# Setup row norms moved to a TensorE ones-column product over squared x_t, and the denominator and row-sum products kept wholly on TensorE

A Trainium2 kernel in raw Bass, reviewed for correctness before it was run.

## The reference

~~~python
import numpy as np
import jax
import jax.numpy as jnp
def _softmax(x, axis=-1):
    return jax.nn.softmax(x, axis=axis)
def _gelu(x):
    return jax.nn.gelu(x, approximate=True)
def _silu(x):
    return jax.nn.silu(x)
def _sigmoid(x):
    return jax.nn.sigmoid(x)
def _layernorm(x, axis=-1, eps=1e-05):
    m = jnp.mean(x, axis=axis, keepdims=True)
    v = jnp.var(x, axis=axis, keepdims=True)
    return (x - m) / jnp.sqrt(v + eps)
def _scatter_add(tgt, idx, src, axis=0):
    return tgt.at[idx].add(src)
def _segment_sum(src, seg, n):
    return jax.ops.segment_sum(src, seg, n)
kernel_name = 'mk_adj_resnorm_d2_adj_r2_3b35c4'
def setup_inputs(seed: int=0):
    np.random.seed(seed)
    _w = jnp.asarray
    def _rec_inputs():
        import jax
        import jax.numpy as jnp
        _gk = jax.random.key(seed)
        x = -6.503e-05 + 0.07158 * jax.random.normal(jax.random.fold_in(_gk, 1), (8192, 128), jnp.float32)
        _a = jax.random.bernoulli(jax.random.fold_in(_gk, 2), 0.000244141, (8192, 8192))
        _a = jnp.logical_or(_a, jnp.eye(8192, dtype=bool))
        _af = _a.astype(jnp.float32)
        _af = _af / jnp.maximum(_af.sum(-1, keepdims=True), 1.0)
        adj = _af
        return (x, adj)
    x, adj = _rec_inputs()
    def _L0_gnn_setup():
        import jax, jax.numpy as jnp
        import numpy as np
        EPS = 1e-05
        MIN_NORM = 1e-15
        def _norm(x):
            return jnp.maximum(jnp.linalg.norm(x, axis=-1, keepdims=True), MIN_NORM)
        def _artanh(x):
            return jnp.arctanh(jnp.clip(x, -1.0 + EPS, 1.0 - EPS))
        def expmap0(u):
            un = _norm(u)
            return jnp.tanh(un) * u / un
        def logmap0(y):
            yn = _norm(y)
            return _artanh(yn) * y / yn
        def mobius_matvec(W, x):
            mx = x @ W
            xn = _norm(x)
            mxn = _norm(mx)
            res = jnp.tanh(mxn / xn * _artanh(xn)) * mx / mxn
            zero = jnp.all(mx == 0.0, axis=-1, keepdims=True)
            return jnp.where(zero, 0.0, res)
        def mobius_scalar_mul(r, x):
            xn = _norm(x)
            return jnp.tanh(r * _artanh(xn)) * x / xn
        def _clamp_abs(x, eps=1e-10):
            return jnp.where(x >= 0.0, jnp.maximum(x, eps), jnp.minimum(x, -eps))
        key = jax.random.key(seed)
        k1, k2, k3 = jax.random.split(key, 3)
        N, D_IN, D_OUT = (4096, 128, 128)
        AVG_DEG = 64.0
        v = 0.1 * jax.random.normal(k1, (N, D_IN), dtype=jnp.float32)
        X = expmap0(v)
        mask = (jax.random.uniform(k2, (N, N)) < AVG_DEG / N).astype(jnp.float32)
        mask = mask + jnp.eye(N, dtype=jnp.float32)
        A_hat = mask / mask.sum(-1, keepdims=True)
        W = jax.random.uniform(k3, (D_IN, D_OUT), dtype=jnp.float32)
        return {'X': X, 'A_hat': A_hat, 'W': W}
    _L0_gnn_all = _L0_gnn_setup()
    _L0_gnn_in = {k: v for k, v in _L0_gnn_all.items() if k in ('W',)}
    del _L0_gnn_all
    def _L1_gnn_setup():
        import jax, jax.numpy as jnp
        import numpy as np
        IN_DIM = 128
        OUT_DIM = 128
        N = 8192
        key = jax.random.key(seed)
        k_x, k_adj, k_w, k_b = jax.random.split(key, 4)
        x = jax.random.normal(k_x, (N, IN_DIM), dtype=jnp.float32)
        adj = jax.random.uniform(k_adj, (N, N), dtype=jnp.float32)
        bound = 1.0 / np.sqrt(2 * IN_DIM)
        W = jax.random.uniform(k_w, (OUT_DIM, 2 * IN_DIM), dtype=jnp.float32, minval=-bound, maxval=bound)
        b = jax.random.uniform(k_b, (OUT_DIM,), dtype=jnp.float32, minval=-bound, maxval=bound)
        return {'x': x, 'adj': adj, 'W': W, 'b': b}
    _L1_gnn_all = _L1_gnn_setup()
    _L1_gnn_in = {k: v for k, v in _L1_gnn_all.items() if k in ('W', 'b')}
    del _L1_gnn_all
    return {'x': x, 'adj': adj, 'L0_gnn_W': _L0_gnn_in['W'], 'L1_gnn_W': _L1_gnn_in['W'], 'L1_gnn_b': _L1_gnn_in['b']}
def reference(x, adj, L0_gnn_W, L1_gnn_W, L1_gnn_b):
    import jax
    import jax.numpy as jnp
    def _L0_gnn_ref(X, A_hat, W):
        import jax, jax.numpy as jnp
        import numpy as np
        EPS = 1e-05
        MIN_NORM = 1e-15
        def _norm(x):
            return jnp.maximum(jnp.linalg.norm(x, axis=-1, keepdims=True), MIN_NORM)
        def _artanh(x):
            return jnp.arctanh(jnp.clip(x, -1.0 + EPS, 1.0 - EPS))
        def expmap0(u):
            un = _norm(u)
            return jnp.tanh(un) * u / un
        def logmap0(y):
            yn = _norm(y)
            return _artanh(yn) * y / yn
        def mobius_matvec(W, x):
            mx = x @ W
            xn = _norm(x)
            mxn = _norm(mx)
            res = jnp.tanh(mxn / xn * _artanh(xn)) * mx / mxn
            zero = jnp.all(mx == 0.0, axis=-1, keepdims=True)
            return jnp.where(zero, 0.0, res)
        def mobius_scalar_mul(r, x):
            xn = _norm(x)
            return jnp.tanh(r * _artanh(xn)) * x / xn
        def _clamp_abs(x, eps=1e-10):
            return jnp.where(x >= 0.0, jnp.maximum(x, eps), jnp.minimum(x, -eps))
        XW = mobius_matvec(W, X)
        sq = jnp.sum(XW * XW, axis=-1, keepdims=True)
        gamma = 2.0 / jnp.maximum(1.0 - sq, EPS)
        nominator = A_hat @ (gamma * XW)
        denominator = _clamp_abs(A_hat @ (gamma - 1.0))
        two_mean = nominator / denominator
        m = mobius_scalar_mul(0.5, two_mean)
        r = A_hat.sum(-1, keepdims=True)
        AXW = mobius_scalar_mul(r, m)
        return expmap0(jax.nn.relu(logmap0(AXW)))
    def _L1_gnn_ref(x, adj, W, b):
        import jax, jax.numpy as jnp
        import numpy as np
        IN_DIM = 128
        OUT_DIM = 128
        N = 8192
        h_N = jnp.matmul(adj, x)
        h_cat = jnp.concatenate([x, h_N], axis=-1)
        out = jnp.maximum(jnp.einsum('nd,od->no', h_cat, W) + b, 0.0)
        return out
    x = _layernorm(x + _L0_gnn_ref(x, adj, L0_gnn_W), axis=-1)
    x = _layernorm(x + _L1_gnn_ref(x, adj, L1_gnn_W, L1_gnn_b), axis=-1)
    return x
_drawn_inputs = setup_inputs
def setup_inputs(seed=0):
    import zlib
    import numpy as np
    out = dict(_drawn_inputs(seed))
    spreads = {}
    factors = {}
    for name, (base, spread) in spreads.items():
        noise = np.random.default_rng([zlib.crc32(name.encode()), seed]).standard_normal(out[name].shape)
        drawn = base * np.exp(spread * noise) if base else spread * noise
        out[name] = jnp.asarray(drawn.astype(out[name].dtype))
    for name, factor in factors.items():
        out[name] = (out[name] * factor).astype(out[name].dtype)
    return out
~~~

## The kernel before

This version passed the check below.

Parts that the change does not touch are left out, as marked.

~~~python
from contextlib import ExitStack
import numpy as np
import concourse.bass as bass
from concourse import mybir
F32 = mybir.dt.float32
F32R = mybir.dt.float32r
BF16 = mybir.dt.bfloat16
ALU = mybir.AluOpType
ACT = mybir.ActivationFunctionType
X_AXIS = mybir.AxisListType.X
P = 128
N = 8192
D = 128
BLOCK = 1024
NB = N // BLOCK
TPB = BLOCK // P
NT = N // P
GT = 2
GROUPS = TPB // GT
BANK = 512
HALVES = BLOCK // BANK
SPLIT_SLOTS = 2
PLAIN = (0, 2)
EXT_BY_DVE = (1, 3)
EXT_BY_DVE_BUSY = (1,)
EXT = 2
QUAD = 32
QUADS = P // QUAD
EPS = 1e-5
MIN_NORM_SQ = 1e-30
DEN_EPS = 1e-10
CLIP = float(np.float32(1.0) - np.float32(EPS))
ATANH_CLIP = float(np.arctanh(np.float64(np.float32(CLIP))))
SERIES_BELOW = 0.25
SERIES = [1.0 / 15, 1.0 / 13, 1.0 / 11, 1.0 / 9, 1.0 / 7, 1.0 / 5, 1.0 / 3]
CHUNK_TILES = BANK // P
CHUNKS = NT // CHUNK_TILES
SLICES = NT // TPB
QUARTERS = 4
def build(nc, adj_t, x, x_t, w0, w1_t, bias, out):
    with ExitStack() as ctx:
        def sb(name, shape, dt=F32):
            return ctx.enter_context(nc.sbuf_tensor(name, shape, dt))
        def ps(name, shape):
            return ctx.enter_context(nc.psum_tensor(name, shape, F32))
        def sem(name):
            return ctx.enter_context(nc.semaphore(name))
        feats = sb("feats", [P, 2, NT, D])
        partial = sb("partial", [P, NB, BLOCK])
        raw = sb("raw", [P, GROUPS, GT, BLOCK])
        a_hi = sb("a_hi", [P, SPLIT_SLOTS, GT, BLOCK], F32R)
# ... lines 52 to 59 left out
        x_res = sb("x_res", [P, TPB, D])
        big_a = sb("big_a", [P, TPB, D])
        big_b = sb("big_b", [P, TPB, D])
        x1_t = sb("x1_t", [P, BLOCK])
        y_out = sb("y_out", [P, TPB, D])
        w0_sb = sb("w0_sb", [P, D])
        w1_sb = sb("w1_sb", [P, 2, D])
        bias_sb = sb("bias_sb", [1, D])
        ones_row = sb("ones_row", [1, P])
        ident = sb("ident", [P, P])
        columns = sb("columns", [P, EXT, EXT])
        add_quads = sb("add_quads", [P, EXT])
        zeros = sb("zeros", [P, P], BF16)
        ext_rows = sb("ext_rows", [P, TPB, EXT])
        halves = sb("halves", [P, TPB, 6])
        st = sb("st", [P, 20, TPB])
        st0 = sb("st0", [P, 12, NT])
        x_rows = feats[:, 1]
        ext_acc = (x1_t[:], y_out[:].rearrange("p t d -> p (t d)"))
        x_cols = partial[:].rearrange("p a b -> p (a b)")
        p_l0 = ps("p_l0", [P, BLOCK])
        p_ext = ps("p_ext", [P, BLOCK])
        p_l1 = ps("p_l1", [P, BLOCK])
        p_misc = ps("p_misc", [P, BLOCK])
        banks = [t[:, h * BANK:(h + 1) * BANK] for t in (p_l0, p_ext, p_l1, p_misc) for h in range(HALVES)]
        misc_rows = p_misc[:].rearrange("p (t d) -> p t d", d=D)
        ident_zeroed = sem("ident_zeroed")
        ident_ready = sem("ident_ready")
        consts_ready = sem("consts_ready")
        add_quads_ready = sem("add_quads_ready")
        weights_landed = sem("weights_landed")
        linear_weights_landed = sem("linear_weights_landed")
        x_rows_landed = [sem(f"x_rows_landed{q}") for q in range(QUARTERS)]
        x_cols_landed = [sem(f"x_cols_landed{q}") for q in range(QUARTERS)]
        x_squared = sem("x_squared")
        x_sq_summed = sem("x_sq_summed")
        mx_sq_summed = sem("mx_sq_summed")
        mx_ready = sem("mx_ready")
        mx_copied = sem("mx_copied")
        setup_ratio = sem("setup_ratio")
        setup_norms_sq = sem("setup_norms_sq")
        setup_norms = sem("setup_norms")
        setup_log = sem("setup_log")
# ... lines 103 to 151 left out
        def wide(stat, width=D):
            return stat.unsqueeze(2).to_broadcast([P, stat.shape[1], width])
        def fused(result, a, scalar, b, op_a, op_b):
            return nc.vector.scalar_tensor_tensor(out=result, in0=a, scalar=scalar, in1=b, op0=op_a, op1=op_b)
        def artanh(dve, steps, c, ratio_out, ratio_sem):
            num, den = ratio_out
            steps.done(dve, nc.vector.tensor_scalar(den, c, -1.0, 1.0, ALU.mult, ALU.add))
            steps.done(dve, nc.vector.reciprocal(den, den))
            fused(num, c, 1.0, den, ALU.add, ALU.mult).then_inc(ratio_sem, 1)
        def artanh_end(dve, steps, c, log, t1, t2, result):
            steps.done(dve, nc.vector.tensor_tensor(t1, c, c, ALU.mult))
# ... lines 163 to 169 left out
        def refine_root(dve, steps, square, root, t):
            steps.done(dve, nc.vector.reciprocal(t, root))
            steps.done(dve, fused(t, t, 0.5, square, ALU.mult, ALU.mult))
            steps.done(dve, fused(root, root, 0.5, t, ALU.mult, ALU.add))
        def moments(dve, steps, rows, mean, var, var_sem):
            for t in range(TPB):
                last = nc.vector.bn_stats(halves[:, t], rows[:, t])
# ... lines 177 to 183 left out
            steps.done(dve, nc.vector.tensor_tensor(var, deviations, gap, ALU.add))
            nc.vector.tensor_scalar(var, var, 1.0 / D, EPS, ALU.mult, ALU.add).then_inc(var_sem, 1)
        def normalize(dve, steps, rows, mean, var, std, t1, tile):
            refine_root(dve, steps, var, std, t1)
            steps.done(dve, nc.vector.reciprocal(t1, std))
# ... lines 189 to 192 left out
        def down(top, k):
            return k * -1 + top
        def visit_1a(i, j):
            return i * (2 * NB - 2) + j * 2
        def visit_1b(i, j):
            return i * (2 * NB - 2) + j * 2 + 2 * NB
        def visit_2a(j):
            return j * 2 + 2 * NB * NB
        def visit_2b(u, v):
            return u * (u + 1) + v * 2 + 2 * NB * (NB + 1)
        def acc_2(s):
            return (p_l1, p_l0)[s % 2]
        block = ctx.enter_context(nc.Block())
        @block.sync
        def _(sp):
            x_view = x.rearrange("(t p) d -> p t d", p=P)
            sp.dma_start(w0_sb[:], w0).then_inc(weights_landed, 16)
            for q in range(QUARTERS):
                cols = slice(q * (N // QUARTERS), (q + 1) * (N // QUARTERS))
                tiles = slice(q * (NT // QUARTERS), (q + 1) * (NT // QUARTERS))
                sp.dma_start(x_cols[:, cols], x_t[:, cols]).then_inc(x_cols_landed[q], 16)
                sp.dma_start(x_rows[:, tiles], x_view[:, tiles]).then_inc(x_rows_landed[q], 16)
            sp.dma_start(w1_sb[:], w1_t.rearrange("(c p) o -> p c o", p=P)).then_inc(linear_weights_landed, 16)
            sp.dma_start(bias_sb[:], bias).then_inc(linear_weights_landed, 16)
            def load(i, j, n2, after_layer0=True):
                for g in range(GROUPS):
                    if after_layer0:
                        sp.wait_ge(ext_taken, n2 * (GROUPS // 2) + g + 1 - GROUPS)
                    elif g in PLAIN:
                        sp.wait_ge(split_slot_free, n2 * (GROUPS // 2) + g + 1 - GROUPS + SPLIT_SLOTS)
                    else:
                        sp.wait_ge(a_lo_ready, n2 * (TPB // 2) + GT * (g + 1) - TPB)
                    sp.dma_start(raw[:, g], adj_t[i, j, g]).then_inc(raw_landed[g], 16)
            for g in range(GROUPS):
                sp.dma_start(raw[:, g], adj_t[0, 0, g]).then_inc(raw_landed[g], 16)
            with sp.Fori(1, NB) as j:
                load(0, j, visit_1a(0, j))
# ... lines 230 to 237 left out
            with sp.Fori(0, NB - 1) as u:
                with sp.Fori(0, u + 1) as v:
                    load(down(NB - 1, u), down(NB - 1, v), visit_2b(u, v), after_layer0=False)
        @block.gpsimd
        def _(pool):
            nc.gpsimd.memset(ident[:], 0.0).then_inc(ident_zeroed, 1)
            nc.gpsimd.memset(zeros[:], 0.0).then_inc(consts_ready, 1)
            nc.gpsimd.memset(ones_row[:], 1.0).then_inc(consts_ready, 1)
            pool.wait_ge(ident_zeroed, 1)
            nc.gpsimd.affine_select(out=ident[:], in_=ident[:], compare_op=ALU.not_equal, fill=1.0, base=0,
                                    pattern=[[-1, P]], channel_multiplier=1).then_inc(ident_ready, 1)
            for c in range(SLICES):
                if c % (SLICES // QUARTERS) == 0:
                    pool.wait_ge(x_rows_landed[c // (SLICES // QUARTERS)], 16)
                if c >= 2:
                    pool.wait_ge(x_sq_summed, c - 1)
                rows = x_rows[:, c * TPB:(c + 1) * TPB]
                nc.gpsimd.tensor_tensor((y_out, x_res)[c % 2][:], rows, rows, ALU.mult).then_inc(x_squared, 1)
            pool.wait_ge(x_sq_summed, SLICES)
            x_view = x.rearrange("(b t p) d -> b p t d", p=P, t=TPB)
            pool.dma_start(x_res[:], x_view[0]).then_inc(x_res_landed, 16)
            with pool.Fori(1, NB) as i:
                pool.wait_ge(x1_ready, i)
                pool.dma_start(x_res[:], x_view[i]).then_inc(x_res_landed, 16)
            y_view = out.rearrange("(b t p) d -> b p t d", p=P, t=TPB)
            def stage_x1(i):
                nc.gpsimd.tensor_copy(x_res[:], feats[:, 1, bass.ds(i * TPB, TPB)]).then_inc(x1_staged, 1)
            def store(rows, s):
                pool.wait_ge(y_ready, s + 1)
                pool.dma_start(y_view[rows], y_out[:]).then_inc(y_stored, 16)
                pool.wait_ge(y_stored, s * 16 + 16)
                pool.sem_inc(y_free, 1)
            pool.sem_inc(y_free, 1)
            pool.wait_ge(x1_ready, NB)
            stage_x1(0)
            pool.wait_ge(x1t_ready, 1)
            stage_x1(NB - 1)
            store(0, 0)
            with pool.Fori(1, NB - 1) as s:
                pool.wait_ge(x1t_ready, s + 1)
                stage_x1(down(NB - 1, s))
                store(down(NB, s), s)
            store(1, NB - 1)
            pool.wait_ge(y_stored, 16 * NB)
        @block.tensor
        def _(pe):
            pe.sem_inc(split_slot_free, SPLIT_SLOTS)
            pe.wait_ge(ident_ready, 1)
            pe.wait_ge(consts_ready, 2)
            pe.wait_ge(add_quads_ready, 1)
            pe.wait_ge(weights_landed, 16)
            for c in range(CHUNKS):
                if c % (CHUNKS // QUARTERS) == 0:
                    pe.wait_ge(x_cols_landed[c // (CHUNKS // QUARTERS)], 16)
                if c >= len(banks):
                    pe.wait_ge(mx_copied, c - len(banks) + 1)
                for t in range(CHUNK_TILES):
                    mm = pe.matmul(banks[c % len(banks)][:, t * D:(t + 1) * D],
                                   x_cols[:, (c * CHUNK_TILES + t) * P:(c * CHUNK_TILES + t + 1) * P],
                                   w0_sb[:], start=True, stop=True)
                mm.then_inc(mx_ready, 1)
            def products(acc, stationary, moving, start):
                for h in range(HALVES):
                    mm = pe.matmul(acc[:, h * BANK:(h + 1) * BANK], stationary,
                                   moving[:, h * BANK:(h + 1) * BANK],
                                   start=start, stop=False, skip_group_check=True)
                return mm
            def extra_products(g, first):
                for t in range(GT):
                    for h in range(HALVES):
                        rows = (t * HALVES + (h + g) % HALVES) * QUAD
                        mm = pe.matmul(p_ext[rows:rows + QUAD, h * BANK:(h + 1) * BANK], f_ext[:, g % SPLIT_SLOTS, t],
                                       raw[:, g, t, h * BANK:(h + 1) * BANK],
                                       start=first and g < HALVES, stop=False, skip_group_check=True)
                mm.then_inc(ext_taken, 1)
            def visit(n2, layer0, layer1, first0=False, first1=False, between=None, acc_l1=p_l1,
                      plain=(), by_dve=()):
                for g in range(GROUPS):
                    if between and g in between:
                        between[g]()
                    s = g % SPLIT_SLOTS
                    group = n2 * (GROUPS // 2) + g
                    if g in plain:
                        pe.wait_ge(f_hi_ready, group + 1)
                        pe.wait_ge(raw_landed[g], n2 * 8 + 16)
                        for t in range(GT):
                            mm = products(acc_l1, f_plain[:, PLAIN.index(g), t], raw[:, g, t],
                                          first1 and g == 0 and t == 0)
                        mm.then_inc(split_slot_free, 1)
                        continue
                    pe.wait_ge(f_ready, group * 2 + 2)
                    for t in range(GT):
                        pe.wait_ge(a_lo_ready, group * GT + (t + 1))
                        start = g == 0 and t == 0
                        hi, lo = a_hi[:, s, t], a_lo[:, s, t]
                        if layer0 and t == GT - 1 and g not in by_dve:
                            extra_products(g, first0)
                        if layer0:
                            products(p_l0, f_hi[:, s, 0, t], hi, first0 and start)
                            products(p_l0, f_hi[:, s, 0, t], lo, False)
                            mm = products(p_l0, f_lo[:, s, 0, t], hi, False)
                            if t == GT - 1 and g in by_dve:
                                mm.then_inc(ext_taken, 1)
                        if layer1:
                            products(acc_l1, f_hi[:, s, 1, t], hi, first1 and start)
                            products(acc_l1, f_hi[:, s, 1, t], lo, False)
                            mm = products(acc_l1, f_lo[:, s, 1, t], hi, False)
                    mm.then_inc(split_slot_free, 1)
            def close(acc=p_l0):
                pe.matmul(acc[:, 0:1], zeros[:, 0:P], zeros[:, 0:1], start=False, stop=False,
                          skip_group_check=True).then_inc(sums_ready, 1)
            def turn_rows(i):
                pe.wait_ge(l0_copied, i + 1)
                for t in range(TPB):
                    pe.transpose(misc_rows[:, t], sums_t[:, t * P:(t + 1) * P], ident[:])
                pe.wait_ge(ext_copied, i + 1)
            def turn_ext(i, bank):
                pe.wait_ge(partial_copied, i + 1)
                for t in range(TPB):
                    parts = [(ext_t, add_quads[:])]
                    if not isinstance(i, int) or i > 0:
                        parts += [(ext_acc[e], columns[:, e]) for e in range(EXT)]
                    for part, to_column in parts:
                        mm = pe.matmul(bank[:, t * EXT:(t + 1) * EXT], part[:, t * P:(t + 1) * P], to_column,
                                       start=part is ext_t, stop=part is parts[-1][0])
                mm.then_inc(rows_ready, 1)
            pe.wait_ge(mx_copied, CHUNKS)
            visit(0, True, False, first0=True)
            with pe.Fori(1, NB) as j:
                visit(visit_1a(0, j), True, False)
            close()
            turn_rows(0)
            visit(visit_1a(1, 1), True, False, first0=True, between={1: lambda: turn_ext(0, p_l1)})
            with pe.Fori(2, NB) as j:
                visit(visit_1a(1, j), True, False)
            visit(visit_1b(1, 0), True, True, first1=True, by_dve=EXT_BY_DVE)
            close()
            def known_columns(i):
                pe.wait_ge(ext_read, i)
                peeled = 1 if isinstance(i, int) and i == 2 else 2
                for j in range(peeled):
                    visit(visit_1b(i, j), True, True, first1=j == 0, by_dve=EXT_BY_DVE_BUSY)
                with pe.Fori(peeled, i) as j:
                    visit(visit_1b(i, j), True, True, by_dve=EXT_BY_DVE)
                close()
            def rows_1(i):
                turn_rows(i - 1)
                visit(visit_1a(i, i), True, False, first0=True, between={1: lambda: turn_ext(i - 1, p_l1)})
                if not isinstance(i, int) or i + 1 < NB:
                    with pe.Fori(i + 1, NB) as j:
                        visit(visit_1a(i, j), True, False)
                known_columns(i)
            rows_1(2)
            with pe.Fori(3, NB - 1) as i:
                rows_1(i)
            rows_1(NB - 1)
            def turn_x1(s):
                pe.wait_ge(x1_staged, s + 1)
                if isinstance(s, int) and s == 0:
                    pe.wait_ge(ext_read, NB)
                else:
                    pe.wait_ge(x1t_copied, s)
                for t in range(TPB):
                    mm = pe.transpose(p_ext[:, t * P:(t + 1) * P], x_res[:, t], ident[:])
                mm.then_inc(x1t_ready, 1)
            def linear(s):
                if isinstance(s, int) and s == 0:
# ... lines 405 to 409 left out
                for t in range(TPB):
# ... lines 411 to 413 left out
                    mm = pe.matmul(o, ones_row[:], bias_sb[:], start=False, stop=True)
                mm.then_inc(linear_ready, 1)
            turn_rows(NB - 1)
            turn_ext(NB - 1, p_ext)
# ... lines 418 to 442 left out
        def _(act):
            per_slice = TPB // CHUNK_TILES
            for c in range(CHUNKS):
# ... lines 446 to 448 left out
                if c >= 2 * per_slice:
                    act.wait_ge(mx_sq_summed, c // per_slice - 1)
                part = c % per_slice * CHUNK_TILES
                nc.scalar.activation((big_a, big_b)[c // per_slice % 2][:, part:part + CHUNK_TILES], bank,
                                     ACT.Square).then_inc(mx_copied, 1)
            act.wait_ge(setup_norms_sq, 1)
            nc.scalar.activation(st0[:, 8:10], st0[:, 0:2], ACT.Sqrt).then_inc(setup_norms, 1)
            act.wait_ge(setup_ratio, 1)
            nc.scalar.activation(st0[:, 2], st0[:, 2], ACT.Ln).then_inc(setup_log, 1)
            act.wait_ge(setup_angle, 1)
            nc.scalar.activation(st0[:, 10], st0[:, 2], ACT.Tanh).then_inc(setup_tanh, 1)
            nc.scalar.activation(st0[:, 11], st0[:, 2], ACT.Exp, scale=-2.0).then_inc(setup_tanh, 1)
            def split(n2, j, g, layer0, layer1, x1_blocks, between, plain):
                s = g % SPLIT_SLOTS
                group = n2 * (GROUPS // 2) + g
                act.wait_ge(split_slot_free, group + 1)
                tiles = bass.ds(j * TPB + g * GT, GT)
                if layer0 and not layer1:
                    act.wait_ge(feats_ready, j + 1)
                    nc.scalar.activation(f_hi[:, s, 0], feats[:, 0, tiles], ACT.Copy).then_inc(f_hi_ready, 1)
                elif g in plain:
                    act.wait_ge(x1_ready, x1_blocks)
                    nc.scalar.activation(f_plain[:, PLAIN.index(g)], feats[:, 1, tiles], ACT.Copy)\
                        .then_inc(f_hi_ready, 1)
                elif layer1 and not layer0:
                    act.wait_ge(x1_ready, x1_blocks)
                    nc.scalar.activation(f_hi[:, s, 1], feats[:, 1, tiles], ACT.Copy).then_inc(f_hi_ready, 1)
                else:
                    act.wait_ge(x1_ready, x1_blocks)
                    nc.scalar.activation(f_hi[:, s], feats[:, :, tiles], ACT.Copy).then_inc(f_hi_ready, 1)
                if g not in plain:
                    act.wait_ge(raw_landed[g], n2 * 8 + 16)
                for t in range(GT):
                    if g not in plain:
                        nc.scalar.activation(a_hi[:, s, t], raw[:, g, t], ACT.Copy)\
                            .then_inc(a_hi_ready, 1 + GT if t == 0 and g - 1 in plain else 1)
                    if g * GT + t in between:
                        between[g * GT + t]()
            def visit(n2, j, layer0, layer1, between=None, x1_blocks=None, plain=()):
                for g in range(GROUPS):
                    split(n2, j, g, layer0, layer1, j + 1 if x1_blocks is None else x1_blocks,
                          between or {}, plain)
            def copy_l0(i):
                act.wait_ge(sums_ready, i + 1)
                nc.scalar.activation(sums_t[:], p_l0[:], ACT.Copy).then_inc(l0_copied, 1)
                nc.scalar.activation(ext_t[:], p_ext[:], ACT.Copy).then_inc(ext_copied, 1)
            def table(func, result, source, source_ready, result_ready):
                return lambda i: (act.wait_ge(source_ready, i + 1),
                                  nc.scalar.activation(result, source, func).then_inc(result_ready, 1))
            square_mean = table(ACT.Square, big_b[:], big_a[:], mean_ready, mean_squared)
# ... lines 499 to 504 left out
            loose = {1: copy_l0, 6: square_mean, 8: root_mean, 10: log_ratio, 14: root_relu, 16: tanh_relu,
                     19: root_var}
            def part(i, table, k):
                return {h - k * TPB: (lambda f=f: f(i)) for h, f in table.items() if h // TPB == k}
            with act.Fori(0, NB) as j:
# ... lines 510 to 514 left out
            visit(visit_1b(1, 0), 0, True, True)
            def rows_1(i, table):
                visit(visit_1a(i, i), i, True, False, part(i - 1, table, 0))
                if not isinstance(i, int) or i + 1 < NB:
# ... lines 519 to 529 left out
            def copy_x1t(s):
                act.wait_ge(x1t_ready, s + 1)
                nc.scalar.activation(x1_t[:], p_ext[:], ACT.Copy).then_inc(x1t_copied, 1)
            root_1 = table(ACT.Sqrt, st[:, 18], st[:, 17], var1_ready, std1_ready)
            relu_1 = table(ACT.Relu, big_a[:], misc_rows, linear_ready, linear_read)
# ... lines 535 to 548 left out
            act.wait_ge(y_ready, NB - 1)
            relu_1(NB - 1)
            root_1(NB - 1)
        @block.vector
        def _(dve):
            nc.vector.memset(f_ext[:], 0.0)
            for e in range(EXT):
                for column in range(EXT):
                    nc.vector.memset(columns[:, e, column:column + 1], float(column == e))
            dve.wait_ge(ident_ready, 1)
            nc.vector.tensor_reduce(add_quads[:], ident[:].rearrange("p (q c) -> p c q", q=QUADS)[:, 0:EXT],
                                    X_AXIS, ALU.add).then_inc(add_quads_ready, 1)
            setup = Steps()
            x_norm_sq, mx_norm_sq, ratio, clipped, t1, t2, scale, g1 = (st0[:, c] for c in range(8))
            x_norm, mx_norm, tanh, q = (st0[:, c] for c in range(8, 12))
            for c in range(SLICES):
                tiles = slice(c * TPB, (c + 1) * TPB)
                dve.wait_ge(x_squared, c + 1)
                nc.vector.tensor_reduce(x_norm_sq[:, tiles], (y_out, x_res)[c % 2][:], X_AXIS, ALU.add)\
                    .then_inc(x_sq_summed, 1)
                dve.wait_ge(mx_copied, (c + 1) * TPB // CHUNK_TILES)
                nc.vector.tensor_reduce(mx_norm_sq[:, tiles], (big_a, big_b)[c % 2][:], X_AXIS, ALU.add)\
                    .then_inc(mx_sq_summed, 1)
            dve.wait_ge(x_sq_summed, SLICES)
            dve.wait_ge(mx_sq_summed, SLICES)
            nc.vector.tensor_scalar(st0[:, 0:2], st0[:, 0:2], MIN_NORM_SQ, None, ALU.max).then_inc(setup_norms_sq, 1)
            dve.wait_ge(setup_norms, 1)
            refine_root(dve, setup, st0[:, 0:2], st0[:, 8:10], st0[:, 2:4])
            setup.done(dve, nc.vector.tensor_scalar(clipped, x_norm, CLIP, None, ALU.min))
            artanh(dve, setup, clipped, (ratio, t1), setup_ratio)
            setup.done(dve, nc.vector.reciprocal(g1, x_norm))
            setup.done(dve, nc.vector.tensor_tensor(g1, g1, mx_norm, ALU.mult))
# ... lines 581 to 591 left out
            gamma = t2
            setup.done(dve, nc.vector.tensor_scalar(q, q, EPS, None, ALU.max))
            setup.done(dve, nc.vector.reciprocal(gamma, q))
            setup.done(dve, fused(scale, gamma, 2.0, scale, ALU.mult, ALU.mult))
            setup.done(dve, nc.vector.tensor_scalar(extras[:, :, 0], gamma, 2.0, -1.0, ALU.mult, ALU.add))
            def scale_feats(j):
                tiles = slice(j * TPB, (j + 1) * TPB)
                nc.vector.tensor_tensor(feats[:, 0, tiles], feats[:, 0, tiles], wide(scale[:, tiles]),
                                        ALU.mult).then_inc(feats_ready, 1)
            scale_feats(0)
            def add_extras(j, g, t, fresh):
                g1_of_tile = extras[:, bass.ds(j * TPB + g * GT + t, 1), 0]
                if fresh:
                    nc.vector.tensor_scalar(ext_acc[0], raw[:, g, t], g1_of_tile, None, ALU.mult)
                    nc.vector.tensor_copy(ext_acc[1], raw[:, g, t])
                else:
                    fused(ext_acc[0], raw[:, g, t], g1_of_tile, ext_acc[0], ALU.mult, ALU.add)
                    nc.vector.tensor_tensor(ext_acc[1], ext_acc[1], raw[:, g, t], ALU.add)
            def split(n2, j, g, layer0, layer1, between, plain, by_dve, fresh):
                s = g % SPLIT_SLOTS
                group = n2 * (GROUPS // 2) + g
                tiles = bass.ds(j * TPB + g * GT, GT)
                if g in plain:
                    for t in range(GT):
                        if g * GT + t in between:
                            between[g * GT + t]()
                    return
                after_plain = g - 1 in plain
                dve.wait_ge(f_hi_ready, group + 1)
                which = slice(0 if layer0 else 1, 2 if layer1 else 1)
                for w in range(which.start, which.stop):
                    low = nc.vector.tensor_tensor(f_lo[:, s, w], feats[:, w, tiles],
                                                  f_hi[:, s, w].bitcast(F32), ALU.subtract)
                    if w == which.start:
                        low.then_inc(f_ready, 1 if layer0 and g not in by_dve else 4 if after_plain else 2)
                if layer0 and g not in by_dve:
                    nc.vector.tensor_copy(f_ext[:, s, :, 0:EXT], extras[:, tiles]).then_inc(f_ready, 1)
                for t in range(GT):
                    dve.wait_ge(a_hi_ready, group * GT + (t + 1))
                    if g in by_dve:
                        dve.wait_ge(a_lo_ready, group * GT + t)
                        add_extras(j, g, t, fresh and g == by_dve[0] and t == 0)
                    nc.vector.tensor_tensor(a_lo[:, s, t], raw[:, g, t], a_hi[:, s, t].bitcast(F32),
                                            ALU.subtract)\
                        .then_inc(a_lo_ready, 1 + GT if t == 0 and after_plain else 1)
                    if g * GT + t in between:
                        between[g * GT + t]()
            def visit(n2, j, layer0, layer1, between=None, plain=(), by_dve=(), fresh=False):
                for g in range(GROUPS):
                    split(n2, j, g, layer0, layer1, between or {}, plain, by_dve, fresh)
            def copy_partial(i, steps):
                dve.wait_ge(sums_ready, i + 1)
                if isinstance(i, int) and i == 0:
                    nc.vector.memset(partial[:, i], 0.0).then_inc(partial_copied, 1)
                else:
                    nc.vector.tensor_copy(partial[:, i], p_l1[:]).then_inc(partial_copied, 1)
            (den, weight, sign, mean_sq, norm, clipped_0, log, s1, s2, _, relu_sq, relu_root_, tanh_0, mean, var,
             std, mean_1, var_1, std_1, s3) = (st[:, c] for c in range(20))
# ... lines 650 to 663 left out
            def mean_length(i, steps):
                dve.wait_ge(mean_squared, i + 1)
                steps.done(dve, nc.vector.tensor_reduce(mean_sq, big_b[:], X_AXIS, ALU.add))
                nc.vector.tensor_scalar(mean_sq, mean_sq, MIN_NORM_SQ, None, ALU.max).then_inc(mean_norm_sq, 1)
            def artanh_begin(i, steps):
                dve.wait_ge(mean_norm, i + 1)
# ... lines 670 to 680 left out
            def relu_length(i, steps):
# ... lines 682 to 684 left out
                steps.done(dve, nc.vector.tensor_reduce(relu_sq, big_b[:], X_AXIS, ALU.add))
                nc.vector.tensor_scalar(relu_sq, relu_sq, MIN_NORM_SQ, None, ALU.max).then_inc(relu_norm_sq, 1)
            def relu_root_end(i, steps):
                dve.wait_ge(relu_root, i + 1)
                steps.done(dve, nc.vector.reciprocal(s1, relu_root_))
                steps.done(dve, fused(s1, s1, 0.5, relu_sq, ALU.mult, ALU.mult))
                fused(relu_root_, relu_root_, 0.5, s1, ALU.mult, ALU.add).then_inc(relu_norm, 1)
            def residual_0(i, steps):
                dve.wait_ge(relu_tanh, i + 1)
# ... lines 694 to 701 left out
            def x1_end(i, steps):
                dve.wait_ge(std0_ready, i + 1)
                normalize(dve, steps, big_a, mean, var, std, s1,
                          lambda t: feats[:, 1, i * TPB + t] if isinstance(i, int) else
                          feats[:, 1, bass.ds(i * TPB + t, 1)].rearrange("p a d -> p (a d)")).then_inc(x1_ready, 1)
            tight = {1: copy_partial, 4: read_ext, 5: two_mean, 6: mean_length, 7: artanh_begin, 8: artanh_weight,
                     9: relu_length, 10: relu_root_end, 11: residual_0, 12: moments_0, 13: x1_end}
            loose = {1: copy_partial, 4: read_ext, 5: two_mean, 7: mean_length, 9: artanh_begin, 11: artanh_weight,
                     13: relu_length, 15: relu_root_end, 17: residual_0, 18: moments_0, 20: x1_end}
            POST_STEPS = 45
            END_STEPS = 9
            def part(i, steps, table, k):
                return {h - k * TPB: (lambda f=f: f(i, steps)) for h, f in table.items() if h // TPB == k}
            visit(0, 0, True, False, {t: (lambda j=t + 1: scale_feats(j)) for t in range(NB - 1)})
# ... lines 716 to 721 left out
            steps = end_1(0)
            for k in range(3):
                visit(visit_1a(1, 1 + k), 1 + k, True, False, part(0, steps, loose, k))
            check(steps, POST_STEPS)
            with dve.Fori(4, NB) as j:
                visit(visit_1a(1, j), j, True, False)
            visit(visit_1b(1, 0), 0, True, True, by_dve=EXT_BY_DVE, fresh=True)
            def rows_1(i, table):
                steps = end_1(i - 1)
                visit(visit_1a(i, i), i, True, False, part(i - 1, steps, table, 0))
                if not isinstance(i, int) or i + 1 < NB:
                    with dve.Fori(i + 1, NB) as j:
                        visit(visit_1a(i, j), j, True, False)
                peeled = max(table) // TPB
                for j in range(peeled):
                    visit(visit_1b(i, j), j, True, True, part(i - 1, steps, table, j + 1),
                          by_dve=EXT_BY_DVE_BUSY, fresh=j == 0)
                check(steps, POST_STEPS)
                with dve.Fori(peeled, i) as j:
                    visit(visit_1b(i, j), j, True, True, by_dve=EXT_BY_DVE)
            rows_1(2, tight)
            with dve.Fori(3, NB - 1) as i:
                rows_1(i, loose)
            rows_1(NB - 1, loose)
            def add_sums(i, s, acc):
                dve.wait_ge(sums_ready, NB + s + 1)
                nc.vector.tensor_tensor(sums_t[:], acc[:], partial[:, i], ALU.add).then_inc(hn_copied, 1)
            def residual_1(i, s, steps):
                dve.wait_ge(linear_read, s + 1)
# ... lines 751 to 754 left out
            def y_end(s, steps):
                dve.wait_ge(std1_ready, s + 1)
                dve.wait_ge(y_free, s + 1)
                normalize(dve, steps, big_a, mean_1, var_1, std_1, s3, lambda t: y_out[:, t]).then_inc(y_ready, 1)
            def end_2(s):
                return Steps(END_STEPS * s + (setup.n + POST_STEPS * NB))
# ... lines 761 to 789 left out
def kernel(x, adj, L0_gnn_W, L1_gnn_W, L1_gnn_b):
# ... lines 791 to 803 left out
    ins = [nc.dram_tensor(n, a.shape, F32, kind="ExternalInput").ap() for n, a in arrays.items()]
    out = nc.dram_tensor("out", (N, D), F32, kind="ExternalOutput").ap()
# ... lines 806 to 809 left out
~~~

## The change

The setup no longer loads x in row layout. VectorE and GpSimd square the transposed x already in SBUF, and TensorE multiplies each squared tile by a column of ones, so the 64 columns of squared norms arrive in one PSUM bank. In the main phase every group of a layer-0 visit now computes its two extra sums with `extra_products`, which removes the VectorE accumulators `ext_acc` and the matrices that folded them in. With no groups treated specially, the TensorE row loop becomes one `Fori(2, NB - 1)` plus a last row.

~~~diff
--- before.py
+++ after.py
@@ -20,10 +20,8 @@
 BANK = 512
 HALVES = BLOCK // BANK
 SPLIT_SLOTS = 2
 PLAIN = (0, 2)
-EXT_BY_DVE = (1, 3)
-EXT_BY_DVE_BUSY = (1,)
 EXT = 2
 QUAD = 32
 QUADS = P // QUAD
 EPS = 1e-5
@@ -35,8 +33,9 @@
 SERIES = [1.0 / 15, 1.0 / 13, 1.0 / 11, 1.0 / 9, 1.0 / 7, 1.0 / 5, 1.0 / 3]
 CHUNK_TILES = BANK // P
 CHUNKS = NT // CHUNK_TILES
 SLICES = NT // TPB
+SQUARED_BY = (0, 1, 0, 0, 1, 0, 0, 1)
 QUARTERS = 4
 def build(nc, adj_t, x, x_t, w0, w1_t, bias, out):
     with ExitStack() as ctx:
         def sb(name, shape, dt=F32):
@@ -66,33 +65,34 @@
         w1_sb = sb("w1_sb", [P, 2, D])
         bias_sb = sb("bias_sb", [1, D])
         ones_row = sb("ones_row", [1, P])
         ident = sb("ident", [P, P])
-        columns = sb("columns", [P, EXT, EXT])
+        ones_col = sb("ones_col", [P, 1])
         add_quads = sb("add_quads", [P, EXT])
         zeros = sb("zeros", [P, P], BF16)
         ext_rows = sb("ext_rows", [P, TPB, EXT])
         halves = sb("halves", [P, TPB, 6])
         st = sb("st", [P, 20, TPB])
         st0 = sb("st0", [P, 12, NT])
-        x_rows = feats[:, 1]
-        ext_acc = (x1_t[:], y_out[:].rearrange("p t d -> p (t d)"))
+        x_squares = feats[:, 1].rearrange("p t d -> p (t d)")
         x_cols = partial[:].rearrange("p a b -> p (a b)")
         p_l0 = ps("p_l0", [P, BLOCK])
         p_ext = ps("p_ext", [P, BLOCK])
         p_l1 = ps("p_l1", [P, BLOCK])
         p_misc = ps("p_misc", [P, BLOCK])
-        banks = [t[:, h * BANK:(h + 1) * BANK] for t in (p_l0, p_ext, p_l1, p_misc) for h in range(HALVES)]
+        all_banks = [t[:, h * BANK:(h + 1) * BANK] for t in (p_l0, p_ext, p_l1, p_misc) for h in range(HALVES)]
+        banks = all_banks[:-1]
+        p_x_norms = all_banks[-1]
         misc_rows = p_misc[:].rearrange("p (t d) -> p t d", d=D)
         ident_zeroed = sem("ident_zeroed")
         ident_ready = sem("ident_ready")
         consts_ready = sem("consts_ready")
+        ones_col_ready = sem("ones_col_ready")
         add_quads_ready = sem("add_quads_ready")
         weights_landed = sem("weights_landed")
         linear_weights_landed = sem("linear_weights_landed")
-        x_rows_landed = [sem(f"x_rows_landed{q}") for q in range(QUARTERS)]
         x_cols_landed = [sem(f"x_cols_landed{q}") for q in range(QUARTERS)]
-        x_squared = sem("x_squared")
+        x_squared = [sem(f"x_squared{w}") for w in range(2)]
         x_sq_summed = sem("x_sq_summed")
         mx_sq_summed = sem("mx_sq_summed")
         mx_ready = sem("mx_ready")
         mx_copied = sem("mx_copied")
@@ -204,15 +204,12 @@
             return (p_l1, p_l0)[s % 2]
         block = ctx.enter_context(nc.Block())
         @block.sync
         def _(sp):
-            x_view = x.rearrange("(t p) d -> p t d", p=P)
             sp.dma_start(w0_sb[:], w0).then_inc(weights_landed, 16)
             for q in range(QUARTERS):
                 cols = slice(q * (N // QUARTERS), (q + 1) * (N // QUARTERS))
-                tiles = slice(q * (NT // QUARTERS), (q + 1) * (NT // QUARTERS))
                 sp.dma_start(x_cols[:, cols], x_t[:, cols]).then_inc(x_cols_landed[q], 16)
-                sp.dma_start(x_rows[:, tiles], x_view[:, tiles]).then_inc(x_rows_landed[q], 16)
             sp.dma_start(w1_sb[:], w1_t.rearrange("(c p) o -> p c o", p=P)).then_inc(linear_weights_landed, 16)
             sp.dma_start(bias_sb[:], bias).then_inc(linear_weights_landed, 16)
             def load(i, j, n2, after_layer0=True):
                 for g in range(GROUPS):
@@ -246,15 +243,13 @@
             pool.wait_ge(ident_zeroed, 1)
             nc.gpsimd.affine_select(out=ident[:], in_=ident[:], compare_op=ALU.not_equal, fill=1.0, base=0,
                                     pattern=[[-1, P]], channel_multiplier=1).then_inc(ident_ready, 1)
             for c in range(SLICES):
-                if c % (SLICES // QUARTERS) == 0:
-                    pool.wait_ge(x_rows_landed[c // (SLICES // QUARTERS)], 16)
-                if c >= 2:
-                    pool.wait_ge(x_sq_summed, c - 1)
-                rows = x_rows[:, c * TPB:(c + 1) * TPB]
-                nc.gpsimd.tensor_tensor((y_out, x_res)[c % 2][:], rows, rows, ALU.mult).then_inc(x_squared, 1)
-            pool.wait_ge(x_sq_summed, SLICES)
+                if SQUARED_BY[c] == 1:
+                    pool.wait_ge(x_cols_landed[c // (SLICES // QUARTERS)], 16)
+                    part = slice(c * BLOCK, (c + 1) * BLOCK)
+                    nc.gpsimd.tensor_tensor(x_squares[:, part], x_cols[:, part], x_cols[:, part], ALU.mult)\
+                        .then_inc(x_squared[1], 1)
             x_view = x.rearrange("(b t p) d -> b p t d", p=P, t=TPB)
             pool.dma_start(x_res[:], x_view[0]).then_inc(x_res_landed, 16)
             with pool.Fori(1, NB) as i:
                 pool.wait_ge(x1_ready, i)
@@ -284,8 +279,9 @@
             pe.sem_inc(split_slot_free, SPLIT_SLOTS)
             pe.wait_ge(ident_ready, 1)
             pe.wait_ge(consts_ready, 2)
             pe.wait_ge(add_quads_ready, 1)
+            pe.wait_ge(ones_col_ready, 1)
             pe.wait_ge(weights_landed, 16)
             for c in range(CHUNKS):
                 if c % (CHUNKS // QUARTERS) == 0:
                     pe.wait_ge(x_cols_landed[c // (CHUNKS // QUARTERS)], 16)
@@ -295,8 +291,16 @@
                     mm = pe.matmul(banks[c % len(banks)][:, t * D:(t + 1) * D],
                                    x_cols[:, (c * CHUNK_TILES + t) * P:(c * CHUNK_TILES + t + 1) * P],
                                    w0_sb[:], start=True, stop=True)
                 mm.then_inc(mx_ready, 1)
+                per_slice = TPB // CHUNK_TILES
+                if c % per_slice == per_slice - 1:
+                    k = c // per_slice
+                    pe.wait_ge(x_squared[SQUARED_BY[k]], SQUARED_BY[:k + 1].count(SQUARED_BY[k]))
+                    for t in range(k * TPB, (k + 1) * TPB):
+                        mm = pe.matmul(p_x_norms[:, t:t + 1], x_squares[:, t * P:(t + 1) * P], ones_col[:],
+                                       start=True, stop=True)
+            mm.then_inc(x_sq_summed, 1)
             def products(acc, stationary, moving, start):
                 for h in range(HALVES):
                     mm = pe.matmul(acc[:, h * BANK:(h + 1) * BANK], stationary,
                                    moving[:, h * BANK:(h + 1) * BANK],
@@ -310,9 +314,9 @@
                                        raw[:, g, t, h * BANK:(h + 1) * BANK],
                                        start=first and g < HALVES, stop=False, skip_group_check=True)
                 mm.then_inc(ext_taken, 1)
             def visit(n2, layer0, layer1, first0=False, first1=False, between=None, acc_l1=p_l1,
-                      plain=(), by_dve=()):
+                      plain=()):
                 for g in range(GROUPS):
                     if between and g in between:
                         between[g]()
                     s = g % SPLIT_SLOTS
@@ -329,16 +333,14 @@
                     for t in range(GT):
                         pe.wait_ge(a_lo_ready, group * GT + (t + 1))
                         start = g == 0 and t == 0
                         hi, lo = a_hi[:, s, t], a_lo[:, s, t]
-                        if layer0 and t == GT - 1 and g not in by_dve:
+                        if layer0 and t == GT - 1:
                             extra_products(g, first0)
                         if layer0:
                             products(p_l0, f_hi[:, s, 0, t], hi, first0 and start)
                             products(p_l0, f_hi[:, s, 0, t], lo, False)
                             mm = products(p_l0, f_lo[:, s, 0, t], hi, False)
-                            if t == GT - 1 and g in by_dve:
-                                mm.then_inc(ext_taken, 1)
                         if layer1:
                             products(acc_l1, f_hi[:, s, 1, t], hi, first1 and start)
                             products(acc_l1, f_hi[:, s, 1, t], lo, False)
                             mm = products(acc_l1, f_lo[:, s, 1, t], hi, False)
@@ -353,14 +355,10 @@
                 pe.wait_ge(ext_copied, i + 1)
             def turn_ext(i, bank):
                 pe.wait_ge(partial_copied, i + 1)
                 for t in range(TPB):
-                    parts = [(ext_t, add_quads[:])]
-                    if not isinstance(i, int) or i > 0:
-                        parts += [(ext_acc[e], columns[:, e]) for e in range(EXT)]
-                    for part, to_column in parts:
-                        mm = pe.matmul(bank[:, t * EXT:(t + 1) * EXT], part[:, t * P:(t + 1) * P], to_column,
-                                       start=part is ext_t, stop=part is parts[-1][0])
+                    mm = pe.matmul(bank[:, t * EXT:(t + 1) * EXT], ext_t[:, t * P:(t + 1) * P],
+                                   add_quads[:], start=True, stop=True)
                 mm.then_inc(rows_ready, 1)
             pe.wait_ge(mx_copied, CHUNKS)
             visit(0, True, False, first0=True)
             with pe.Fori(1, NB) as j:
@@ -369,29 +367,26 @@
             turn_rows(0)
             visit(visit_1a(1, 1), True, False, first0=True, between={1: lambda: turn_ext(0, p_l1)})
             with pe.Fori(2, NB) as j:
                 visit(visit_1a(1, j), True, False)
-            visit(visit_1b(1, 0), True, True, first1=True, by_dve=EXT_BY_DVE)
+            visit(visit_1b(1, 0), True, True, first1=True)
             close()
             def known_columns(i):
                 pe.wait_ge(ext_read, i)
-                peeled = 1 if isinstance(i, int) and i == 2 else 2
-                for j in range(peeled):
-                    visit(visit_1b(i, j), True, True, first1=j == 0, by_dve=EXT_BY_DVE_BUSY)
-                with pe.Fori(peeled, i) as j:
-                    visit(visit_1b(i, j), True, True, by_dve=EXT_BY_DVE)
+                visit(visit_1b(i, 0), True, True, first1=True)
+                with pe.Fori(1, i) as j:
+                    visit(visit_1b(i, j), True, True)
                 close()
-            def rows_1(i):
+            with pe.Fori(2, NB - 1) as i:
                 turn_rows(i - 1)
                 visit(visit_1a(i, i), True, False, first0=True, between={1: lambda: turn_ext(i - 1, p_l1)})
-                if not isinstance(i, int) or i + 1 < NB:
-                    with pe.Fori(i + 1, NB) as j:
-                        visit(visit_1a(i, j), True, False)
+                with pe.Fori(i + 1, NB) as j:
+                    visit(visit_1a(i, j), True, False)
                 known_columns(i)
-            rows_1(2)
-            with pe.Fori(3, NB - 1) as i:
-                rows_1(i)
-            rows_1(NB - 1)
+            i = NB - 1
+            turn_rows(i - 1)
+            visit(visit_1a(i, i), True, False, first0=True, between={1: lambda: turn_ext(i - 1, p_l1)})
+            known_columns(i)
             def turn_x1(s):
                 pe.wait_ge(x1_staged, s + 1)
                 if isinstance(s, int) and s == 0:
                     pe.wait_ge(ext_read, NB)
@@ -551,28 +546,29 @@
             root_1(NB - 1)
         @block.vector
         def _(dve):
             nc.vector.memset(f_ext[:], 0.0)
-            for e in range(EXT):
-                for column in range(EXT):
-                    nc.vector.memset(columns[:, e, column:column + 1], float(column == e))
+            nc.vector.memset(ones_col[:], 1.0).then_inc(ones_col_ready, 1)
             dve.wait_ge(ident_ready, 1)
             nc.vector.tensor_reduce(add_quads[:], ident[:].rearrange("p (q c) -> p c q", q=QUADS)[:, 0:EXT],
                                     X_AXIS, ALU.add).then_inc(add_quads_ready, 1)
             setup = Steps()
             x_norm_sq, mx_norm_sq, ratio, clipped, t1, t2, scale, g1 = (st0[:, c] for c in range(8))
             x_norm, mx_norm, tanh, q = (st0[:, c] for c in range(8, 12))
             for c in range(SLICES):
                 tiles = slice(c * TPB, (c + 1) * TPB)
-                dve.wait_ge(x_squared, c + 1)
-                nc.vector.tensor_reduce(x_norm_sq[:, tiles], (y_out, x_res)[c % 2][:], X_AXIS, ALU.add)\
-                    .then_inc(x_sq_summed, 1)
+                if SQUARED_BY[c] == 0:
+                    dve.wait_ge(x_cols_landed[c // (SLICES // QUARTERS)], 16)
+                    cols = slice(c * BLOCK, (c + 1) * BLOCK)
+                    nc.vector.tensor_tensor(x_squares[:, cols], x_cols[:, cols], x_cols[:, cols], ALU.mult)\
+                        .then_inc(x_squared[0], 1)
                 dve.wait_ge(mx_copied, (c + 1) * TPB // CHUNK_TILES)
                 nc.vector.tensor_reduce(mx_norm_sq[:, tiles], (big_a, big_b)[c % 2][:], X_AXIS, ALU.add)\
                     .then_inc(mx_sq_summed, 1)
-            dve.wait_ge(x_sq_summed, SLICES)
+            dve.wait_ge(x_sq_summed, 1)
             dve.wait_ge(mx_sq_summed, SLICES)
-            nc.vector.tensor_scalar(st0[:, 0:2], st0[:, 0:2], MIN_NORM_SQ, None, ALU.max).then_inc(setup_norms_sq, 1)
+            nc.vector.tensor_scalar(x_norm_sq, p_x_norms[:, 0:NT], MIN_NORM_SQ, None, ALU.max)
+            nc.vector.tensor_scalar(mx_norm_sq, mx_norm_sq, MIN_NORM_SQ, None, ALU.max).then_inc(setup_norms_sq, 1)
             dve.wait_ge(setup_norms, 1)
             refine_root(dve, setup, st0[:, 0:2], st0[:, 8:10], st0[:, 2:4])
             setup.done(dve, nc.vector.tensor_scalar(clipped, x_norm, CLIP, None, ALU.min))
             artanh(dve, setup, clipped, (ratio, t1), setup_ratio)
@@ -598,17 +594,9 @@
                 tiles = slice(j * TPB, (j + 1) * TPB)
                 nc.vector.tensor_tensor(feats[:, 0, tiles], feats[:, 0, tiles], wide(scale[:, tiles]),
                                         ALU.mult).then_inc(feats_ready, 1)
             scale_feats(0)
-            def add_extras(j, g, t, fresh):
-                g1_of_tile = extras[:, bass.ds(j * TPB + g * GT + t, 1), 0]
-                if fresh:
-                    nc.vector.tensor_scalar(ext_acc[0], raw[:, g, t], g1_of_tile, None, ALU.mult)
-                    nc.vector.tensor_copy(ext_acc[1], raw[:, g, t])
-                else:
-                    fused(ext_acc[0], raw[:, g, t], g1_of_tile, ext_acc[0], ALU.mult, ALU.add)
-                    nc.vector.tensor_tensor(ext_acc[1], ext_acc[1], raw[:, g, t], ALU.add)
-            def split(n2, j, g, layer0, layer1, between, plain, by_dve, fresh):
+            def split(n2, j, g, layer0, layer1, between, plain):
                 s = g % SPLIT_SLOTS
                 group = n2 * (GROUPS // 2) + g
                 tiles = bass.ds(j * TPB + g * GT, GT)
                 if g in plain:
@@ -622,24 +610,21 @@
                 for w in range(which.start, which.stop):
                     low = nc.vector.tensor_tensor(f_lo[:, s, w], feats[:, w, tiles],
                                                   f_hi[:, s, w].bitcast(F32), ALU.subtract)
                     if w == which.start:
-                        low.then_inc(f_ready, 1 if layer0 and g not in by_dve else 4 if after_plain else 2)
-                if layer0 and g not in by_dve:
+                        low.then_inc(f_ready, 1 if layer0 else 4 if after_plain else 2)
+                if layer0:
                     nc.vector.tensor_copy(f_ext[:, s, :, 0:EXT], extras[:, tiles]).then_inc(f_ready, 1)
                 for t in range(GT):
                     dve.wait_ge(a_hi_ready, group * GT + (t + 1))
-                    if g in by_dve:
-                        dve.wait_ge(a_lo_ready, group * GT + t)
-                        add_extras(j, g, t, fresh and g == by_dve[0] and t == 0)
                     nc.vector.tensor_tensor(a_lo[:, s, t], raw[:, g, t], a_hi[:, s, t].bitcast(F32),
                                             ALU.subtract)\
                         .then_inc(a_lo_ready, 1 + GT if t == 0 and after_plain else 1)
                     if g * GT + t in between:
                         between[g * GT + t]()
-            def visit(n2, j, layer0, layer1, between=None, plain=(), by_dve=(), fresh=False):
+            def visit(n2, j, layer0, layer1, between=None, plain=()):
                 for g in range(GROUPS):
-                    split(n2, j, g, layer0, layer1, between or {}, plain, by_dve, fresh)
+                    split(n2, j, g, layer0, layer1, between or {}, plain)
             def copy_partial(i, steps):
                 dve.wait_ge(sums_ready, i + 1)
                 if isinstance(i, int) and i == 0:
                     nc.vector.memset(partial[:, i], 0.0).then_inc(partial_copied, 1)
@@ -724,22 +709,21 @@
                 visit(visit_1a(1, 1 + k), 1 + k, True, False, part(0, steps, loose, k))
             check(steps, POST_STEPS)
             with dve.Fori(4, NB) as j:
                 visit(visit_1a(1, j), j, True, False)
-            visit(visit_1b(1, 0), 0, True, True, by_dve=EXT_BY_DVE, fresh=True)
+            visit(visit_1b(1, 0), 0, True, True)
             def rows_1(i, table):
                 steps = end_1(i - 1)
                 visit(visit_1a(i, i), i, True, False, part(i - 1, steps, table, 0))
                 if not isinstance(i, int) or i + 1 < NB:
                     with dve.Fori(i + 1, NB) as j:
                         visit(visit_1a(i, j), j, True, False)
                 peeled = max(table) // TPB
                 for j in range(peeled):
-                    visit(visit_1b(i, j), j, True, True, part(i - 1, steps, table, j + 1),
-                          by_dve=EXT_BY_DVE_BUSY, fresh=j == 0)
+                    visit(visit_1b(i, j), j, True, True, part(i - 1, steps, table, j + 1))
                 check(steps, POST_STEPS)
                 with dve.Fori(peeled, i) as j:
-                    visit(visit_1b(i, j), j, True, True, by_dve=EXT_BY_DVE)
+                    visit(visit_1b(i, j), j, True, True)
             rows_1(2, tight)
             with dve.Fori(3, NB - 1) as i:
                 rows_1(i, loose)
             rows_1(NB - 1, loose)
~~~

## The check

The check is the build for the chip, then a run in the instruction-level simulator with its race detector on. The run must end, and the outputs must be finite and agree with the reference within bounds. The ways it can end:

A. it passes
B. a data race: two accesses to the same memory (SBUF, PSUM or DRAM) that nothing orders, a PSUM bank conflict among them
C. a semaphore race: a wait that different increments can meet, or an increment or clear that is not ordered with a wait and can change what the wait sees
D. deadlock or hang: instructions wait on each other for ever, whether the build finds the cycle, the simulator stops, or the run times out
E. NaN or inf turns up in an output or on the way
F. wrong values: finite, but they differ from the reference by more than the check allows
G. a read of memory that was never written or still holds another tile's data, or an access out of bounds
H. the build refuses the kernel: no space, an operand or instruction that the hardware rules do not allow, or a check of the builder such as low-precision accumulation
I. the chip stops the program with an error

## The review, before the run

**Squares.** `x_squares` is `feats[:, 1]`, 8192 fp32 columns, the same width as `x_cols`. GpSimd writes slices 1, 4 and 7; VectorE writes 0, 2, 3, 5 and 6. The slices are disjoint, and each is written after its own `x_cols_landed[c // 2]`.

TensorE waits on one semaphore per writer. The values for k = 0..7 are [0]≥1, [1]≥1, [0]≥2, [0]≥3, [1]≥2, [0]≥4, [0]≥5, [1]≥3. They match five and three increments in program order, so neither semaphore has two producers.

**Setup deadlock.** VectorE squares slice c before its `mx_copied` wait, but after the reduction of slice c-1, which needs 2c chunks copied. TensorE needs the square of slice k only after chunk 2k+1. For example, k = 5 needs VectorE past `mx_copied` ≥ 10; chunks 0..9 were issued before it. ACT's wait on `mx_sq_summed` trails by two slices. No cycle found.

**PSUM banks.** `banks` shrinks to seven, and `c - len(banks) + 1` follows it: chunk 7 waits for one copy, chunk 15 for nine. `p_x_norms` is the upper half of `p_misc`, a separate bank from the seven, so ACT's reads cannot collide with the norm matmuls. ACT's choice of bank sits on an elided line; it must also use `len(banks)`.

**Written bits.** Each norm matmul has `start=True, stop=True` on its own column. The Trainium skill's PSUM page says a starting matmul clears bits over the bank but not data, so earlier columns survive. The mx chunks already put four such matmuls in a bank. All 64 columns are written before VectorE reads `p_x_norms[:, 0:NT]`.

**Norm hand-off.** `x_sq_summed` is raised once, on the last norm matmul, and VectorE waits for 1. Only the second clamp raises `setup_norms_sq`; the first precedes it on the same in-order engine. The second `f_lo` write was already covered the same way, by the following `f_ext` copy.

**Reuse.** `x1_end` overwrites `feats[:, 1]` after VectorE has seen `x_sq_summed`, which follows every square and every TensorE read. `partial` is overwritten after `sums_ready`, behind TensorE's waits for GpSimd's squares. `turn_rows` writes `p_misc` after `l0_copied`, which depends on the finished setup. `x_res` is no longer setup scratch, so its unguarded first DMA conflicts with nothing. `y_out` and `x1_t` also lose their early use.

**Extra sums.** Every layer-0 group now raises `f_ready` by 1 + 1, matching `group * 2 + 2`; the 2 and 4 branches remain for layer 1 alone. `ext_taken` still rises once per group, after TensorE waited for both `a_lo` tiles, so all readers of `raw[g]` are done when SyncE reloads it. `f_ext` slots are guarded by `split_slot_free` through `f_hi_ready`.

The first diagonal visit starts all eight quadrant-and-half pairs of `p_ext` in groups 0 and 1; later visits accumulate. `turn_ext` folds the quadrants with `add_quads` in one closed matmul per tile. No visible use of `ext_acc` or `columns` remains.

**Loops.** `Fori(2, NB - 1)` covers rows 2..6, and row 7 follows with a Python integer. `Fori(i + 1, NB)` and `Fori(1, i)` are non-empty for those rows. Each lambda is called inside its own visit, so rebinding `i` is harmless. VectorE keeps its peeled visits, with the same groups and increments per visit. The row-end `steps.done` calls are unchanged in number, so the step checks hold.

**Operands and numerics.** The norm product is fp32 [128,128] by [128,1], giving one value per row in the layout `st0` expects. Multiplying by 1.0 changes only summation order. The extra sums already used the same fp32 product for the other groups.

**Least trusted place:** the norm bank carved out of `p_misc`, together with the elided ACT read of `banks` and the one-column fp32 matmuls.

Chances: A 88%, B 4%, C 1%, D 2%, E 1%, F 2%, G 1%, H 1%, I 0%.

Forecast: A

## The result

The version passed the check.

## Why

The run passed, so it shows that no access in the executed program was left unordered for the race detector. The reasons below come from reading the code. No earlier try and no run with a part left out is shown, apart from the version before the change, which passed.

**Squares across two writers.** TensorE's wait is `pe.wait_ge(x_squared[SQUARED_BY[k]], SQUARED_BY[:k + 1].count(SQUARED_BY[k]))`. VectorE raises its semaphore five times and GpSimd raises its own three times, each in program order. Each value therefore names exactly one slice. A single shared semaphore waited on with `k + 1` would have let one engine's increment stand in for the other's, and TensorE could have read an unwritten slice (not run).

**The norm bank.** `banks = all_banks[:-1]` keeps the product chunks off `p_x_norms`, and `pe.wait_ge(mx_copied, c - len(banks) + 1)` follows the new count. With eight banks in the rotation, chunk 7 would have taken the norm bank after slices 0 to 2 had put columns 0 to 23 there, and chunk 15 again after slice 6. The four 128-column products of each would have overwritten the norms already there (not run).

Each norm matmul starts on its own column. By the Trainium skill's PSUM page, a start clears the written-bits over the bank and leaves the data. No later matmul adds to an earlier column, so the columns stay good.

**Setup order.** VectorE squares slice k after reducing slice k-1, which needs 2k chunks copied. TensorE issues those before it waits for square k, after chunk 2k+1. The waits never close a cycle.

**Hand-off.** `mm.then_inc(x_sq_summed, 1)` sits on the last norm matmul, and TensorE finishes matmuls in program order, so one increment covers all 64 columns. `setup_norms_sq` sits on the second clamp. On the first clamp it would have let ScalarE take the root of `mx_norm_sq` while VectorE was still clamping it (not run).

**Group counts.** A layer-0 group raises `f_ready` by 1 on the first `f_lo` write and by 1 on the `f_ext` copy, which meets `pe.wait_ge(f_ready, group * 2 + 2)`. Had the first increment stayed at 2 for groups 1 and 3, the total would have been 3 and later waits would have passed early (not run). `ext_taken` still rises once per group, now always in `extra_products`, after both `a_lo` waits. SyncE's reload of `raw[:, g]` keeps its guard.

**Extra sums.** The first visit of a row starts all eight pairs of quadrant and half of `p_ext` in groups 0 and 1. That visit was already wholly on TensorE before the change. The known columns now only add to it, so folding `ext_t` with `add_quads` gives the whole sum.

**Storage used again.** `feats[:, 1]` is rewritten by `x1_end` after VectorE's wait on `x_sq_summed`. `partial` is rewritten after `sums_ready`, which TensorE raises only after it has waited for every square. TensorE next writes `p_misc` in `turn_rows`, after `l0_copied`, which needs VectorE's `f_ready` and therefore its read of the norms.

**What stays open.** ScalarE's choice of bank in the setup is among lines left out. The pass implies that it follows the seven banks, but no line shown proves it. The margin of the values against the bounds is not shown.

## On a chip

A simulator pass does not show that the first clamp's bytes have landed in SBUF when the second clamp's `setup_norms_sq` fires. The VectorE skill page measures stale same-engine reads on the chip between consecutive operations with no semaphore, and finds that one intervening operation removes them. That supports this order but does not test this reader on ScalarE, and no chip run is shown.

## The review in hindsight

The forecast was right. The deciding step was to count the two square semaphores by writer, "The values for k = 0..7 are [0]≥1, [1]≥1, [0]≥2, [0]≥3, [1]≥2, [0]≥4, [0]≥5, [1]≥3", and then to check the setup for a cycle with the k = 5 case. Those two steps covered TensorE's new waits on `x_squared`, which the two engines that write the squares raise.

The bank count and the `f_ready` total of 1 + 1 were also worked out with numbers. The place named as least trusted was fair, because ScalarE's bank choice cannot be seen.

One step was thin. "the first precedes it on the same in-order engine" treats issue order as if it settled when the data becomes visible. The conclusion held in this run, but the argument should have said why the second operation's completion covers the first operation's write.

## What to carry to other kernels

When work is shared between two engines, give each producer its own semaphore and compute each wait as the number of that producer's slices up to and including the one needed. When a bank is taken out of a rotation, check that the reuse distance, the writer's index and the reader's index all shrink together. When a special path is removed, add up each semaphore's increments per group again, since the branch may have carried increments as well as work. When several starting matmuls share a PSUM bank on separate columns, check that none of them is accumulated onto after another has started, since a start clears the written-bits over the bank in the quadrants it writes.
